# A change to a kernel

A Trainium2 kernel in raw Bass. Each change is traced through the code before it is run; then its result is given, and at the end why.

## The inputs

The reference program's inputs, by name, type and shape:

~~~text
x: float32 [50000, 256]
src: int32 [12500]
dst: int32 [12500]
edge_attr_256: float32 [12500, 256]
L0_gnn_W1: float32 [256, 512]
L0_gnn_b1: float32 [512]
L0_gnn_bn_gamma: float32 [512]
L0_gnn_bn_beta: float32 [512]
L0_gnn_W2: float32 [512, 256]
L0_gnn_b2: float32 [256]
L0_gnn_ln_w: float32 [256]
L0_gnn_ln_b: float32 [256]
L0_gnn_gn_w: float32 [256]
L0_gnn_gn_b: float32 [256]
L0_gnn_gn_ms: float32 [256]
L1_gnn_W: float32 [256, 256]
L1_gnn_M: float32 [256, 256]
~~~

## The kernel

This version passes the check below. Parts that the changes do not touch are left out, as marked.

~~~python
import concourse.bass as bass
from concourse import mybir
from contextlib import ExitStack
import math
FP32 = mybir.dt.float32
FP32R = mybir.dt.float32r
I32 = mybir.dt.int32
ALU = mybir.AluOpType
ACT = mybir.ActivationFunctionType
NODES, CH, HID, EDGES = 50000, 256, 512, 12500
P = 128
T = 4
GC = P * T
WHOLE = NODES // GC
NG = WHOLE + 1
LAST = (NODES - WHOLE * GC) // T
COLS = NG * T
UW, RU = 24, 8
# ... lines 19 to 21 left out
ET = -(-EDGES // EP)
EREST = EDGES - EP * (ET - 1)
ST = -(-EDGES // P)
SREST = EDGES - P * (ST - 1)
NO_ROW = 1 << 20
# ... lines 27 to 31 left out
def ring(at, size):
    k, u, r, n = at
    assert n % size == 0
    return u % size, r * (n // size) + u // size
def is_int(k):
    return isinstance(k, int)
def inside(at, n):
    return not is_int(at[0]) or 0 <= at[0] < n
def after(eng, sem, count):
    if not is_int(count) or count > 0:
        eng.wait_ge(sem, count)
def group_shape(k):
    return (LAST, T) if is_int(k) and k == NG - 1 else (P, T)
# ... lines 45 to 47 left out
def group_rows(table, k):
    return table[bass.ds(k * GC, columns(k)), :].rearrange("(p t) c -> p t c", t=T)
# ... lines 50 to 55 left out
def rounds(eng, step, steps, unroll, peel, flush):
    def one_round(i):
        for u in range(unroll):
            step((i * unroll + u, u, i, unroll))
    full = steps // unroll
    for i in range(min(peel, full)):
        one_round(i)
    if peel < full:
        with eng.Fori(peel, full) as i:
            one_round(i)
    for k in range(full * unroll, steps + flush):
        step((k, k % unroll, k // unroll, unroll))
GU, EU = 6, 6
# ... lines 69 to 90 left out
def gnn_kernel(nc, x, src, dst, edge_attr, W1, b1, bn_gamma, bn_beta, W2, b2, ln_w, ln_b,
               gn_w, gn_b, gn_ms, W, M, out):
    sum_table = nc.dram_tensor("sum_table", (ET * P, CH), FP32, kind="Internal").ap()
    id_table = nc.dram_tensor("id_table", (P * COLS, 1), I32, kind="Internal").ap()
# ... lines 95 to 99 left out
    x1_table = nc.dram_tensor("x1_table", (NODES, CH), FP32, kind="Internal").ap()
    x1d_table = nc.dram_tensor("x1d_table", (ET * P, CH), FP32, kind="Internal").ap()
    with ExitStack() as ctx:
        def sb(name, shape, dt=FP32, scope=ctx, side="left"):
            size = 4 * math.prod(shape[1:])
            return scope.enter_context(nc.sbuf_tensor(name, shape, dt, side=side, align_bytes=512 if size >= 512 else 64))
        weights = ctx.enter_context(ExitStack())
        phase = []
        def sem(name):
            phase.append(nc.alloc_semaphore(name))
            return phase[-1]
# ... lines 111 to 129 left out
        own_key = sb("own_key", [P, ET])
        prev_last = sb("prev_last", [P, ET])
        unsorted = sb("unsorted", [1, 1], I32)
# ... lines 133 to 139 stand in the diff
        bnA = sb("bnA", [P, HC])
        bnC = sb("bnC", [P, HC])
        yst = sb("yst", [P, KC, NG, 6])
# ... lines 143 to 148 left out
        def dst_columns(t):
            return dst_table[bass.ds(t * P, P)].rearrange("(a n) -> a n", a=1).broadcast_to([P, P])
# ... lines 151 to 158 left out
        ids_clear = sem("ids_clear")
# ... lines 160 to 188 left out
        h_done = sem("h_done")
        gram_done = sem("gram_done")
        sd_in = [sem(f"sd_in{s}") for s in range(EU)]
# ... lines 192 to 198 stand in the diff
        esd_done = sem("esd_done")
        erc_done = sem("erc_done")
        escaled = sem("escaled")
# ... lines 202 to 208 left out
        q_done = sem("q_done")
        corr_done = sem("corr_done")
        ones_made = sem("ones_made")
# ... lines 212 to 217 stand in the diff
        tot_ps = pair[0][:, 0, 0:CH]
        GH = 3
        with ExitStack() as scope, nc.Block() as block:
            zeros = sb("zeros", [P, 512], scope=scope)
            vec_rows = sb("vec_rows", [24, P], scope=scope)
            dst_f = sb("dst_f", [P, ET], scope=scope)
# ... lines 224 to 226 left out
            edge_id = sb("edge_id", [P, ET], I32, scope=scope)
            no_rows = sb("no_rows", [P, COLS], I32, scope=scope)
            src_rows = sb("src_rows", [ET, P], I32, scope=scope)
            dst_rows = sb("dst_rows", [ET, P], I32, scope=scope)
            next_rows = sb("next_rows", [ET, P], I32, scope=scope)
# ... lines 232 to 239 left out
            place = sb("place", [P, ST, 1], I32, scope=scope)
            edge_pairs = sb("edge_pairs", [P, ST, 2], I32, scope=scope)
# ... lines 242 to 244 left out
            chunk_i = sb("chunk_i", [P, CW], I32, scope=scope)
            keys = sb("keys", [P, CW], scope=scope)
            order_i = sb("order_i", [P, CW], I32, scope=scope)
# ... lines 248 to 275 left out
            def _(sp):
                def group(at):
# ... lines 278 to 283 left out
                    sp.dma_start(xr[0:p, s, 0:n, :], group_rows(x, k)).then_inc(x_in[s], 16)
                def edge(at):
# ... lines 286 to 298 left out
                    if inside(at, ET):
# ... lines 300 to 302 left out
                        sp.dma_start(sum_table[bass.ds(t * P, P), :], e_tot[:, s, 0:CH]).then_inc(sum_out[s], 16)
# ... lines 304 to 311 left out
                sp.dma_start(id_table.rearrange("(p t) a -> p (t a)", t=COLS), no_rows[:]).then_inc(ids_clear, 16)
# ... lines 313 to 315 left out
                unsorted_sp = sp.value_load(unsorted[0:1, 0:1], min_val=0, max_val=1)
# ... lines 317 to 331 left out
                sp.wait_ge(dst_out, 16)
                sp.wait_ge(index_made, 1)
                for k in range(GU, AHEAD):
# ... lines 335 to 342 stand in the diff
            @block.gpsimd
            def _(pool):
                pool.memset(hr[:, :, :, CH:CH + 1], 1.0)
# ... lines 346 to 348 left out
                def edge(t):
                    s = t % EU
                    after(pool, ehn_done, t - EU + 1)
                    pool.nop(nofuse=True)
                    pool.indirect_dma_start(e_s[:, s, :], None, x[:, :],
                                            bass.IndirectOffsetOnAxis(ap=index[:, t, 0:1], axis=0),
                                            bounds_check=NODES - 1, oob_is_err=False).then_inc(sd_in[s], 16)
                    pool.indirect_dma_start(e_d[:, s, :], None, x[:, :],
                                            bass.IndirectOffsetOnAxis(ap=index[:, t, 1:2], axis=0),
                                            bounds_check=NODES - 1, oob_is_err=False).then_inc(sd_in[s], 16)
# ... lines 359 to 361 left out
                    pool.indirect_dma_start(id_table[:, :],
                                            bass.IndirectOffsetOnAxis(ap=spot[:, t:t + 1], axis=0),
                                            index[:, t, 3:4], None,
                                            bounds_check=P * COLS - 1, oob_is_err=False).then_inc(id_out[s], 16)
# ... lines 366 to 371 left out
                with pool.If(pool.value_load(unsorted[0:1, 0:1], min_val=0, max_val=1) > 0):
                    pool.iota(order_i[:], [[1, CW]], base=0, channel_multiplier=0).then_inc(pool_consts, 1)
                    pool.memset(edge_pairs[:], NO_ROW).then_inc(pairs_clear, 1)
# ... lines 375 to 389 left out
                    def move(t, n):
                        if not is_int(t) or t > 0:
                            pool.wait_ge(attr_out, 16 * t)
                            pool.wait_ge(pairs_out, 32 * t)
                        pool.dma_start(attr_tile[0:n, :], edge_attr[bass.ds(t * P, n), :]).then_inc(attr_in, 16)
                        pool.tensor_copy(place_tile[:], place[:, bass.ds(t, 1), 0]).then_inc(tiles_set, 1)
                        pool.tensor_copy(pair_tile[:], edge_pairs[:, bass.ds(t, 1), :].rearrange("p a b -> p (a b)")
# ... lines 397 to 399 left out
                        pool.nop(nofuse=True)
                        where = bass.IndirectOffsetOnAxis(ap=place_tile[:, 0:1], axis=0)
                        pool.indirect_dma_start(sorted_attr[:, :], where, attr_tile[:], None,
                                                bounds_check=ST * P - 1, oob_is_err=False).then_inc(attr_out, 16)
                        for j, table in enumerate((sorted_src, sorted_dst)):
                            pool.indirect_dma_start(table[:, :], where, pair_tile[:, j:j + 1], None,
                                                    bounds_check=ST * P - 1, oob_is_err=False
# ... lines 407 to 412 left out
                    pool.wait_ge(pairs_out, 32 * ST)
                pool.wait_ge(index_made, 1)
                for t in range(ET):
                    edge(t)
# ... lines 417 to 423 stand in the diff
                    one = back(at, 1)
                    if inside(one, NG):
                        k = one[0]
                        s, _ = ring(one, GU)
                        p, n = group_shape(k)
# ... lines 429 to 433 left out
                    if inside(two, NG):
# ... lines 435 to 437 left out
                        p, n = group_shape(k)
                        act.wait_ge(nb_done, k + 1)
                        after(act, gram_done, k - GH + 1)
                        for j in range(n):
                            last = act.activation(hr[0:p, h, j, 0:CH], xr[0:p, s, j, :], ACT.Relu,
                                                  bias=nmr[0:p, bass.ds(k * T + j, 1)],
                                                  scale=rstd[0:p, bass.ds(k * T + j, 1)])
                        last.then_inc(h_done, 1)
                def carry(at, first):
# ... lines 447 to 451 left out
                    source = zeros[0:1, 0:CH] if first else tot_ps[0:1, :]
                    act.activation(e_hs[0:1, s, :], source, ACT.Copy).then_inc(carried, 1)
                def edge(at):
                    if is_int(at[0]) and at[0] == 4:
                        carry((0, 0, 0, EU), True)
                    five = back(at, 5)
                    if inside(five, ET):
                        t = five[0]
                        s, used = ring(five, EU)
# ... lines 461 to 497 left out
            def _(dve):
                def group(at):
                    if inside(at, NG):
                        k = at[0]
                        s, used = ring(at, GU)
                        p, n = group_shape(k)
                        dve.wait_ge(x_in[s], 16 * (used + 1))
# ... lines 505 to 508 left out
                    if inside(two, NG):
# ... lines 510 to 513 left out
                        dve.reciprocal(rstd[0:p, bass.ds(k * T, n)], sd[0:p, s, 0:n]).then_inc(rc_done, 1)
# ... lines 515 to 533 left out
                def edge(at):
                    if inside(at, ET):
                        t = at[0]
                        s, used = ring(at, EU)
                        dve.wait_ge(sd_in[s], 32 * (used + 1))
# ... lines 539 to 562 left out
                    three = back(at, 3)
                    if inside(three, ET):
                        t = three[0]
                        s, used = ring(three, EU)
                        dve.wait_ge(ehn_done, t + 1)
                        dve.wait_ge(ea_in[s], 48 * (used + 1))
                        dve.tensor_tensor(e_hs[:, s, :], e_hs[:, s, :], e_ea[:, s, :],
                                          ALU.add).then_inc(eadd_done, 1)
# ... lines 571 to 577 left out
                    if inside(three, ET):
                        t = three[0]
                        s, used = ring(three, EU)
# ... lines 581 to 587 left out
                    if inside(six, ET):
# ... lines 589 to 592 left out
                        dve.scalar_tensor_tensor(out=e_q[:, s, 0:CH + 1], in0=e_tot[:, s, 0:CH + 1],
                                                 scalar=once_last[:, bass.ds(t, 1)], in1=e_hd[:, s, 0:CH + 1], op0=ALU.mult,
                                                 op1=ALU.add).then_inc(q_done, 1)
# ... lines 596 to 598 left out
                dve.memset(no_rows[:], NO_ROW).then_inc(pads, 1)
# ... lines 600 to 609 left out
                dve.reduce_max(falls[:, P:P + 1], falls[:, 1:P], axis=mybir.AxisListType.X).then_inc(falls_made, 1)
                dve.wait_ge(falls_turned, 1)
                dve.reduce_max(any_fall[:], pair[1][0:1, 1, 0:ET], axis=mybir.AxisListType.X).then_inc(falls_made, 1)
# ... lines 613 to 615 left out
                with dve.If(dve.value_load(unsorted[0:1, 0:1], min_val=0, max_val=1) > 0):
# ... lines 617 to 623 left out
                    for c in range(SC):
# ... lines 625 to 630 left out
                        with dve.Fori(0, ST) as t:
                            done = c * ST * 3 + t * 3
                            dve.scalar_tensor_tensor(out=apart[:], in0=keys[:], scalar=key[:, bass.ds(t, 1)],
                                                     in1=order_f[:], op0=ALU.subtract,
                                                     op1=ALU.add).then_inc(steps_made, 1)
                            dve.wait_ge(steps_made, done + 1)
                            dve.tensor_scalar(apart[:], apart[:], edge_no[:, c, bass.ds(t, 1)], None,
                                              ALU.is_lt).then_inc(steps_made, 1)
                            dve.wait_ge(steps_made, done + 2)
                            dve.reduce_sum(counts[:, c, bass.ds(t, 1)], apart[:],
                                           axis=mybir.AxisListType.X).then_inc(steps_made, 1)
                            dve.wait_ge(steps_made, done + 3)
                    for c in range(1, SC):
                        dve.tensor_tensor(counts[:, 0, :], counts[:, 0, :], counts[:, c, :],
                                          ALU.add).then_inc(steps_made, 1)
# ... lines 646 to 657 left out
                dve.tensor_copy(dst_f[:], pair[1][:, 0, P:P + ET])
                dve.tensor_copy(next_f[:], pair[1][:, 0, 2 * P:2 * P + ET])
                dve.memset(prev_last[:, 0:1], -1.0)
# ... lines 661 to 667 stand in the diff
                dve.wait_ge(idx_chain, 3)
                dve.tensor_copy(carry_key[0:1, :], prev_last[0:1, :])
                dve.memset(own_key[0:1, :], -1.0)
                dve.tensor_scalar(key_tmp[:], last_of[:], -float(NO_ROW), float(NO_ROW), ALU.mult,
                                  ALU.add).then_inc(idx_chain, 1)
                dve.wait_ge(idx_chain, 4)
                dve.tensor_tensor(key_tmp[:], key_tmp[:], dst_f[:], ALU.add).then_inc(idx_chain, 1)
                dve.wait_ge(idx_chain, 5)
                dve.tensor_copy(index[:, :, 2], key_tmp[:])
                dve.wait_ge(pool_consts, 1)
                dve.tensor_copy(index[:, :, 3], edge_id[:])
                dve.tensor_scalar(real_edge[:], dst_f[:], float(NODES), 2.0, ALU.is_lt, ALU.mult).then_inc(idx_chain, 1)
# ... lines 680 to 685 left out
                node = index[:, :, 2]
                dve.tensor_scalar(parts[:, 0, :], node, 2, P - 1, ALU.logical_shift_right, ALU.bitwise_and)
                dve.tensor_scalar(parts[:, 1, :], node, 9, 2, ALU.logical_shift_right, ALU.logical_shift_left)
                dve.tensor_scalar(parts[:, 2, :], node, T - 1, None, ALU.bitwise_and)
                dve.tensor_scalar(parts[:, 3, :], node, 16, 16, ALU.logical_shift_right,
                                  ALU.logical_shift_left).then_inc(spot_parts, 1)
                dve.wait_ge(spot_parts, 1)
                dve.scalar_tensor_tensor(out=parts[:, 0, :], in0=parts[:, 0, :], scalar=float(COLS),
                                         in1=parts[:, 1, :], op0=ALU.mult, op1=ALU.add)
                dve.tensor_tensor(parts[:, 2, :], parts[:, 2, :], parts[:, 3, :], ALU.add).then_inc(spot_parts, 1)
                dve.wait_ge(spot_parts, 2)
# ... lines 697 to 702 stand in the diff
                dve.wait_ge(split_done, 1)
                dve.tensor_tensor(W1l[:], W1s[:], W1h[:].bitcast(FP32), ALU.subtract)
                dve.tensor_tensor(W2l[:], W2s[:], W2h[:].bitcast(FP32), ALU.subtract)
# ... lines 706 to 712 left out
            def _(pe):
# ... lines 714 to 718 left out
                def add(o, a, b):
                    return pe.matmul(o, a, b, start=False, stop=False, skip_group_check=True)
                def group(at):
# ... lines 722 to 726 left out
                    p, n = group_shape(k)
                    pe.wait_ge(h_done, k + 1)
                    for j in range(n):
                        h = hr[0:p, s, j, 0:CH + 1]
                        add(G[:, 0:CH + 1], h[:, 0:P], h)
                        last = add(G[:, CH + 1:CH + 2 + P], h[:, P:CH], h[:, P:CH + 1])
                    last.then_inc(gram_done, 1)
                def edge(at):
                    seven = back(at, 7)
                    if inside(seven, ET):
# ... lines 737 to 741 left out
                        add(B[1][:, 0:CH + 1], e_tot[:, s, P:CH], q).then_inc(corr_done, 1)
# ... lines 743 to 778 left out
        N = float(NODES)
        bn_ready = sem("bn_ready")
        NU = 4
        AU = 2
        KEPT = 2 * NU
        MOST = NG - 7
        NPEEL = KEPT // NU + 2
        kept = ctx.enter_context(ExitStack())
        xy_kept = sb("xy_kept", [P, KEPT, 2, T * CH], scope=kept)
        def stays(k):
            return is_int(k) and k < KEPT
        x2_in = [sem(f"x2_in{s}") for s in range(NU)]
# ... lines 791 to 798 stand in the diff
        h2_done = sem("h2_done")
        t2_made = sem("t2_made")
        th_kept = sem("th_kept")
# ... lines 802 to 810 left out
        with ExitStack() as scope, nc.Block() as block:
            xr = sb("xr2", [P, NU, T, CH], scope=scope)
# ... lines 813 to 817 left out
            Dm = r32[:].rearrange("p a b -> p (a b)")[:, 0:2 * CH]
            WT = r32[:].rearrange("p a b -> p (a b)")[:, 2 * CH:2 * CH + KC * HID].rearrange(
                "p (a b) -> p a b", a=KC)
# ... lines 821 to 827 stand in the diff
            def ybuf(k, s):
                return y_part(xy_kept[:, k, :, :]) if stays(k) else yr[:, s, :, :]
            @block.sync
            def _(sp):
                def step(at):
                    if inside(at, NG):
                        k = at[0]
                        s, used = ring(at, NU)
                        p, n = group_shape(k)
                        if is_int(k) and k < KEPT + NU:
                            after(sp, h2n_done, k - NU + 1)
                        else:
                            after(sp, xh_out[s], 16 * (used - KEPT // NU))
                        sp.dma_start(xbuf(k, s)[0:p, 0:n, :], group_rows(x, k)).then_inc(x2_in[s], 16)
                    three = back(at, 3)
                    if inside(three, NG) and not stays(three[0]):
                        k = three[0]
                        s, _ = ring(three, NU)
                        p, n = group_shape(k)
                        sp.wait_ge(xh2_done, k + 1)
                        sp.dma_start(xh_part(group_block(xy_table, k))[0:p, 0:n, :], xr[0:p, s, 0:n, :]).then_inc(xh_out[s], 16)
                    six = back(at, 6)
                    if inside(six, NG) and not stays(six[0]):
                        k = six[0]
                        s, _ = ring(six, AU)
# ... lines 853 to 864 stand in the diff
                    sp.wait_ge(xh_out[s], 16 * (-(-(NG - s) // NU) - KEPT // NU))
            @block.gpsimd
            def _(pool):
                def step(at):
                    if inside(at, NG):
                        k = at[0]
                        s, _ = ring(at, AU)
                        p, n = group_shape(k)
                        after(pool, t2_made, k - AU + 1)
                        pool.nop(nofuse=True)
                        pool.memset(ar[0:p, s, 0:n, :], 0.0)
# ... lines 876 to 883 stand in the diff
                                                    bounds_check=ET * P - 1, oob_is_err=False
                                                    ).then_inc(a2_in[s], 16)
                    two = back(at, 2)
                    if inside(two, NG):
                        k = two[0]
                        s, _ = ring(two, NU)
                        h, _ = ring(two, AU)
                        p, n = group_shape(k)
                        pool.wait_ge(h2n_done, k + 1)
                        pool.nop(nofuse=True)
                        pool.tensor_tensor(xbuf(k, s)[0:p, 0:n, :], xbuf(k, s)[0:p, 0:n, :], hr[0:p, h, 0:n, :],
                                           ALU.add).then_inc(xh2_done, 1)
                rounds(pool, step, WHOLE - 2, NU, NPEEL, NG - WHOLE + 2 + 2)
            @block.scalar
            def _(act):
                def norm(at):
# ... lines 900 to 902 left out
                    s, used = ring(at, NU)
                    h, _ = ring(at, AU)
                    p, n = group_shape(k)
                    def piece(j):
                        if j == 0:
                            act.wait_ge(x2_in[s], 16 * (used + 1))
                            after(act, h2_done, k - AU + 1)
                            after(act, xh2_done, k - AU + 1)
                        one = act.activation(hr[0:p, h, j, :], xbuf(k, s)[0:p, j, :], ACT.Relu,
                                             bias=nmr[0:p, bass.ds(k * T + j, 1)],
                                             scale=rstd[0:p, bass.ds(k * T + j, 1)])
# ... lines 914 to 925 left out
                def keep_y(at):
# ... lines 927 to 929 left out
                    s, used = ring(at, AU)
# ... lines 931 to 950 left out
                def step(at):
                    keep_y(back(at, 2))
                    keep_high(back(at, -1))
                    pieces = norm(back(at, -2))
                    for m in range(HC):
                        hidden(at, m)
                        for piece in (pieces[0:2], pieces[2:4], [], [])[m]:
                            piece()
# ... lines 959 to 973 left out
            def _(dve):
                def add(at):
# ... lines 976 to 978 left out
                    s, used = ring(at, AU)
                    p, n = group_shape(k)
                    dve.wait_ge(h2n_done, k + 1)
                    dve.wait_ge(a2_in[s], 16 * T * used + 16 * n)
                    dve.tensor_tensor(ar[0:p, s, 0:n, :], ar[0:p, s, 0:n, :], hr[0:p, s, 0:n, :],
                                      ALU.add).then_inc(h2_done, 1)
# ... lines 985 to 1030 left out
                def step(at):
                    stats(back(at, 2), 0)
                    keep_low(back(at, -1))
                    stats(back(at, 2), 1)
                    high(at, 0)
                    low(at, 0)
                    high(at, 1)
                    low(at, 1)
                    add(back(at, -2))
                    high(at, 2)
                    low(at, 2)
                    high(at, 3)
                    low(at, 3)
                    most(at)
# ... lines 1045 to 1073 left out
                dve.tensor_tensor(bnC[:], small[:, 7, :], betav, ALU.add).then_inc(bn_ready, 1)
# ... lines 1075 to 1079 left out
            def _(pe):
# ... lines 1081 to 1122 left out
                def step(at):
                    turn(back(at, -1))
                    for m in range(HC):
                        hidden(at, m)
                        output(back(at, 1), m)
# ... lines 1128 to 1143 left out
                turn((0, 0, 0, NU))
                pe.wait_ge(var_made, 1)
                rounds(pe, step, WHOLE - 2, NU, 1, NG - WHOLE + 2 + 1)
# ... lines 1147 to 1160 left out
        RL = 12
        OL = 4
        LEAD = 10
        ALL = NG
        def skipped(s):
            return 1 if s < KEPT else 0
# ... lines 1167 to 1174 stand in the diff
        st3_done = sem("st3_done")
        var3_done = sem("var3_done")
        sd3_done = sem("sd3_done")
# ... lines 1178 to 1192 left out
        with ExitStack() as scope, nc.Block() as block:
            xyr = sb("xyr", [P, RL - KEPT, 2, T * CH], scope=scope)
            gr = sb("gr", [P, 2, KC, GC], scope=scope)
            x1r = sb("x1r", [P, RU, T, CH], scope=scope)
# ... lines 1197 to 1203 stand in the diff
            r3 = sb("r3", [P, RU, T], scope=scope)
            n3 = sb("n3", [P, RU, T], scope=scope)
            def xy_slot(s):
                return xy_kept[:, s, :, :] if s < KEPT else xyr[:, s - KEPT, :, :]
            def after_load(eng, k, s, used):
                if not stays(k):
                    both = 16 if is_int(k) and k == NG - 1 else 0
                    eng.wait_ge(xy_in[s], 16 * (used + 1 - skipped(s)) + both)
            @block.sync
            def _(sp):
                def load(at):
# ... lines 1215 to 1218 left out
                    p, n = group_shape(k)
                    c = columns(k)
                    if not (is_int(k) and k < RL):
                        sp.wait_ge(x1_done, k - RL + 1)
                        sp.wait_ge(g_done, k - RL + 1)
                    here = group_block(xy_table, k)
                    if is_int(k) and k == NG - 1:
                        sp.dma_start(xh_part(xy_slot(s))[0:p, 0:n, :], xh_part(here)[0:p, 0:n, :]).then_inc(xy_in[s], 16)
                        sp.dma_start(y_part(xy_slot(s))[:, :, 0:c], y_part(here)[:, :, 0:c]).then_inc(xy_in[s], 16)
# ... lines 1228 to 1233 stand in the diff
                        s, _ = ring(two, RU)
                        p, n = group_shape(k)
                        sp.wait_ge(x1_done, k + 1)
                        sp.dma_start(group_rows(x1_table, k), x1r[0:p, s, 0:n, :]).then_inc(x1_out[s], 16)
                    ahead = back(at, -LEAD)
                    if not is_int(ahead[0]) or ahead[0] >= RL:
                        load(ahead)
                    late = back(at, 8)
                    if inside(late, NG):
                        k = late[0]
                        s, _ = ring(late, OL)
                        p, n = group_shape(k)
                        sp.wait_ge(o_done, k + 1)
                        sp.dma_start(group_rows(out, k), orr[0:p, s, 0:n, :]).then_inc(o_out[s], 16)
# ... lines 1248 to 1290 stand in the diff
                for t in range(EARLY):
                    pool.indirect_dma_start(early_rows(t), None, x1_table[:, :],
# ... lines 1293 to 1298 stand in the diff
                    if inside(at, NG):
                        k = at[0]
                        s, used = ring(at, RL)
                        f, _ = ring(at, 2)
                        m = columns(k)
                        after_load(act, k, s, used)
# ... lines 1305 to 1310 left out
                    three = back(at, 3)
                    if inside(three, NG):
                        k = three[0]
                        s, _ = ring(three, RU)
                        p, n = group_shape(k)
                        act.wait_ge(var3_done, k + 1)
                        after(act, rc3_done, k - RU + 1)
# ... lines 1318 to 1330 left out
                    if inside(four, NG):
                        k = four[0]
                        s, _ = ring(four, RU)
                        f, _ = ring(four, 2)
                        p, n = group_shape(k)
                        act.wait_ge(nb3_done, k + 1)
                        after(act, h1t_made, k - 1)
                        for j in range(n):
                            last = act.activation(h1r[0:p, f, j, :], x1r[0:p, s, j, :], ACT.Relu,
# ... lines 1340 to 1346 left out
                rounds(act, step, NG, UW, ALL, 6)
            @block.vector
            def _(dve):
                def step(at):
                    one = back(at, 1)
                    if inside(one, NG):
                        k = one[0]
                        s, used = ring(one, RL)
                        b, bused = ring(one, RU)
                        p, n = group_shape(k)
                        after_load(dve, k, s, used)
# ... lines 1358 to 1364 stand in the diff
                                          flat(pair[0][:, :, :], p, n), ALU.add).then_inc(x1_done, 1)
                    four = back(at, 4)
                    if inside(four, NG):
                        k = four[0]
                        s, _ = ring(four, RU)
                        p, n = group_shape(k)
                        dve.wait_ge(sd3_done, k + 1)
                        after(dve, h1_done, k - RU + 1)
                        dve.reciprocal(r3[0:p, s, 0:n], sd[0:p, s, 0:n]).then_inc(rc3_done, 1)
                    two = back(at, 2)
                    if inside(two, NG):
                        k = two[0]
                        s, _ = ring(two, RU)
                        p, n = group_shape(k)
                        dve.wait_ge(x1_done, k + 1)
                        for j in range(n):
                            last = dve.bn_stats(st6[0:p, s, j, :], x1r[0:p, s, j, :])
                        last.then_inc(st3_done, 1)
                    if inside(four, NG):
                        k = four[0]
                        s, _ = ring(four, RU)
                        p, n = group_shape(k)
# ... lines 1387 to 1390 left out
                    three = back(at, 3)
                    if inside(three, NG):
                        k = three[0]
                        s, _ = ring(three, RU)
                        p, n = group_shape(k)
                        after(dve, sd3_done, k - RU + 1)
# ... lines 1397 to 1402 left out
                    if inside(seven, NG):
                        k = seven[0]
                        s, used = ring(seven, OL)
# ... lines 1406 to 1409 left out
                        dve.scalar_tensor_tensor(out=flat(orr[:, s, :, :], p, n), in0=flat(pair[2][:, :, :], p, n),
                                                 scalar=0.0, in1=flat(x1r[:, b, :, :], p, n),
                                                 op0=ALU.max, op1=ALU.add).then_inc(o_done, 1)
# ... lines 1413 to 1423 left out
                dve.scalar_tensor_tensor(out=E, in0=row[13], scalar=early, in1=y_parts[:, :, 1, 0],
                                         op0=ALU.mult, op1=ALU.add).then_inc(mu_in, 1)
# ... lines 1426 to 1436 left out
                dve.tensor_tensor(row[2], row[1], V, ALU.add).then_inc(vg_in, 1)
# ... lines 1438 to 1449 left out
                dve.tensor_tensor(row[9], row[9], row[8], ALU.add).then_inc(v2_made, 1)
# ... lines 1451 to 1458 left out
                dve.tensor_tensor(gnQ[:], row[11], gnbv, ALU.add).then_inc(gn_ready, 1)
                rounds(dve, step, NG, UW, ALL, 7)
            @block.tensor
            def _(pe):
                def step(at):
                    if inside(at, NG):
                        k = at[0]
                        s, _ = ring(at, 2)
                        p, n = group_shape(k)
                        pe.wait_ge(g_done, k + 1)
                        after(pe, x1_done, k)
                        for j in range(n):
                            for c in range(KC):
                                last = pe.transpose(tile_of(pair[0], j)[0:p, c * P:(c + 1) * P],
                                                    gr[:, s, c, j * p:j * p + p], ident[:])
                        last.then_inc(gt_made, 1)
                        if is_int(k) and k < 6:
                            turn_over(pe, bank[0][:, :], 1)
                    five = back(at, 5)
                    if inside(five, NG):
                        k = five[0]
                        s, _ = ring(five, 2)
                        p, n = group_shape(k)
                        pe.wait_ge(h1_done, k + 1)
                        after(pe, h1t_kept, k)
                        for c in range(KC):
                            for j in range(n):
                                last = pe.transpose(pair[1][:, c, j * p:j * p + p],
                                                    h1r[0:p, s, j, c * P:(c + 1) * P], ident[0:p, 0:p])
                        last.then_inc(h1t_made, 1)
                    six = back(at, 6)
                    if inside(six, NG):
                        k = six[0]
                        s, _ = ring(six, 2)
                        p, n = group_shape(k)
                        pe.wait_ge(h1t_kept, k + 1)
                        after(pe, o_done, k)
                        for j in range(n):
                            for c in range(KC):
                                last = pe.matmul(tile_of(pair[2], j)[0:p, :], h1T[:, s, c, j * p:j * p + p],
                                                 Ws[:, c, :], start=c == 0, stop=c == KC - 1)
                        last.then_inc(u_made, 1)
# ... lines 1501 to 1513 left out
        XU = 28
# ... lines 1515 to 1533 left out
        with ExitStack() as scope, nc.Block() as block:
# ... lines 1535 to 1557 left out
            def _(sp):
                def step(at):
                    t = at[0]
                    s, _ = ring(at, XH)
                    after(sp, sel4_done, t - XH + 1)
                    sp.nop(nofuse=True)
                    sp.dma_start(e_bc[:, s, :], dst_columns(t)).then_inc(bc4_in[s], 16)
                    load_targets(back(at, -2))
                def load_targets(at):
# ... lines 1567 to 1573 left out
                    sp.dma_start(e_d[:, s, :], x1d_table[bass.ds(t * P, P), :]).then_inc(d4_in[s], 16)
# ... lines 1575 to 1578 left out
            def _(pool):
                def gather(t):
# ... lines 1581 to 1583 left out
                    pool.indirect_dma_start(source_rows(s), None, x1_table[:, :],
                                            bass.IndirectOffsetOnAxis(ap=index[:, t, 0:1], axis=0),
                                            bounds_check=NODES - 1, oob_is_err=False).then_inc(s4_in[s], 16)
                def scatter(t):
# ... lines 1588 to 1590 left out
                    pool.indirect_dma_start(out[:, :], bass.IndirectOffsetOnAxis(ap=index[:, t, 2:3], axis=0),
                                            e_o[:, s, :], None, bounds_check=NODES - 1,
                                            oob_is_err=False).then_inc(o4_out[s], 16)
# ... lines 1594 to 1601 left out
            def _(act):
                def step(at):
                    one = back(at, 1)
                    if inside(one, ET):
                        t = one[0]
                        s, _ = ring(one, XU)
                        act.wait_ge(var4_done, t + 1)
                        after(act, rc4_done, t - XU + 1)
                        act.activation(esd[:, s, :], emv[:, s, :, 1], ACT.Sqrt, bias=eps[:]).then_inc(sd4_done, 1)
                    four = back(at, 4)
                    if inside(four, ET):
                        t = four[0]
                        s, _ = ring(four, XH)
                        act.wait_ge(hT4_made, t + 1)
                        after(act, u4_made, t - XH + 1)
                        act.activation(e_hT[:, s, :, :].rearrange("p a b -> p (a b)"), hT_ps4[ring(four, 2)[0]],
                                       ACT.Copy).then_inc(hT4_kept, 1)
                    two = back(at, 2)
                    if inside(two, ET):
                        t = two[0]
                        s, _ = ring(two, XU)
                        h, _ = ring(two, XH)
                        act.wait_ge(nb4_done, t + 1)
                        after(act, sum4_made, t - XH + 1)
                        after(act, hT4_made, t - XH + 1)
                        act.activation(e_hs[:, h, :], source_rows(s), ACT.Relu,
                                       bias=enb[:, s, 0:1], scale=er[:, s, 0:1])
                        act.activation(e_hd[:, h, :], e_d[:, s, :], ACT.Relu,
                                       bias=enb[:, s, 1:2], scale=er[:, s, 1:2]).then_inc(hn4_done, 1)
                rounds(act, step, ET, XU, 2, 4)
            @block.vector
            def _(dve):
                def step(at):
                    if inside(at, ET):
                        t = at[0]
                        s, used = ring(at, XU)
                        dve.wait_ge(d4_in[s], 16 * (used + 1))
                        if not is_early(t):
                            dve.wait_ge(s4_in[s], 16 * (used if s < EARLY else used + 1))
# ... lines 1641 to 1688 left out
                    if inside(six, ET):
                        t = six[0]
                        s, used = ring(six, XU)
                        dve.wait_ge(u4_made, t + 1)
                        after(dve, o4_out[s], 16 * used)
                        dve.scalar_tensor_tensor(out=e_o[:, s, :], in0=u_ps[ring(six, 2)[0]], scalar=0.0, in1=e_d[:, s, :],
                                                 op0=ALU.max, op1=ALU.add).then_inc(o4_done, 1)
                rounds(dve, step, ET, XU, 2, 6)
            @block.tensor
            def _(pe):
                def step(at):
                    three = back(at, 3)
                    if inside(three, ET):
                        t = three[0]
                        s, _ = ring(three, XH)
                        pe.wait_ge(hn4_done, t + 1)
                        pe.wait_ge(sel4_done, t + 1)
                        after(pe, sum4_kept, t - 1)
                        for c in range(KC):
                            last = pe.matmul(sT_ps[ring(three, 2)[0]][:, c * P:(c + 1) * P], e_hs[:, s, c * P:(c + 1) * P],
                                             e_sel[:, s, :], start=True, stop=True)
                        last.then_inc(sum4_made, 1)
                        after(pe, hT4_kept, t - 1)
                        for c in range(KC):
                            last = pe.transpose(hT_ps4[ring(three, 2)[0]][:, c * P:(c + 1) * P],
                                                e_hd[:, s, c * P:(c + 1) * P], ident[:])
                        last.then_inc(hT4_made, 1)
                    five = back(at, 5)
                    if inside(five, ET):
                        t = five[0]
                        s, _ = ring(five, XH)
                        pe.wait_ge(hT4_kept, t + 1)
                        pe.wait_ge(sum4_kept, t + 1)
                        after(pe, o4_done, t - 1)
                        parts = [(e_hT, Ws, c) for c in range(KC)] + [(e_sT, Ms, c) for c in range(KC)]
                        for i, (a, w, c) in enumerate(parts):
                            last = pe.matmul(u_ps[ring(five, 2)[0]], a[:, s, c, :], w[:, c, :],
                                             start=i == 0, stop=i == len(parts) - 1)
                        last.then_inc(u4_made, 1)
# ... lines 1728 to 1747 left out
~~~

## The check

Each version is built for the chip and then run in the instruction-level simulator with its race detector on. The run must end, and the outputs must be finite and agree with the reference within bounds. A version can fail by a data race, a semaphore race, a deadlock, NaN or inf, wrong values, a read of memory that it has not written, or a refusal by the build. The simulator fills memory that was never written with NaN and refuses most reads of bytes that still belong to an earlier tile.

## Change 1, to the kernel above

~~~diff
--- before.py
+++ after.py
@@ -133,7 +133,8 @@
         index = sb("index", [P, ET, 4], I32)
         rstd = sb("rstd", [P, NG * T])
         nmr = sb("nmr", [P, NG * T])
-        ids = sb("ids", [P, 4 * UW * T + RU * T], I32)
+        ids = sb("ids", [P, COLS], I32)
+        groups_up = sb("groups_up", [1, ET], I32)
         sums = sb("sums", [P, 4])
         mh = sb("mh", [P, 2])
         small = sb("small", [P, 16, 4])
@@ -192,7 +193,6 @@
         ea_in = [sem(f"ea_in{s}") for s in range(EU)]
         id_out = [sem(f"id_out{s}") for s in range(EU)]
         sum_out = [sem(f"sum_out{s}") for s in range(EU)]
-        ids_set = sem("ids_set")
         ids_in = sem("ids_in")
         est_done = sem("est_done")
         evar_done = sem("evar_done")
@@ -212,6 +212,7 @@
         index_made = sem("index_made")
         spots_made = sem("spots_made")
         spot_parts = sem("spot_parts")
+        groups_listed = sem("groups_listed")
         split_loaded = sem("split_loaded")
         split_done = sem("split_done")
         G, B = bank[0], (bank[1], pair[2][:, 1, :])
@@ -335,8 +336,7 @@
                     group((k, k % GU, k // GU, GU))
                 mixed_rounds(sp, group, edge, 0, 8)
                 sp.wait_ge(ids_clear, 16)
-                sp.wait_ge(ids_set, 1)
-                sp.dma_start(ids[:, 0:COLS], id_table.rearrange("(p t) a -> p (t a)", t=COLS)).then_inc(ids_in, 16)
+                sp.dma_start(ids[:], id_table.rearrange("(p t) a -> p (t a)", t=COLS)).then_inc(ids_in, 16)
                 sp.wait_ge(ids_in, 16)
                 for s in range(EU):
                     sp.wait_ge(sum_out[s], 16 * (-(-(ET - s) // EU)))
@@ -417,7 +417,6 @@
                 pool.wait_ge(loaded, 16 * 2)
                 for s in range(EU):
                     pool.wait_ge(id_out[s], 16 * (-(-(ET - s) // EU)))
-                pool.memset(ids[:, COLS:], NO_ROW).then_inc(ids_set, 1)
             @block.scalar
             def _(act):
                 def group(at):
@@ -661,7 +660,7 @@
                 dve.tensor_copy(prev_last[:, 1:ET], pair[1][:, 1, 0:ET - 1]).then_inc(idx_chain, 1)
                 dve.wait_ge(idx_chain, 1)
                 dve.tensor_copy(index[:, :, 0], src_f[:])
-                dve.tensor_copy(index[:, :, 1], dst_f[:])
+                dve.tensor_scalar(index[:, :, 1], dst_f[:], float(NODES - 1), None, ALU.min)
                 dve.tensor_tensor(last_of[:], dst_f[:], next_f[:], ALU.not_equal).then_inc(idx_chain, 1)
                 dve.tensor_copy(carry_key[:], dst_f[:])
                 dve.tensor_copy(own_key[:], dst_f[:]).then_inc(idx_chain, 1)
@@ -697,6 +696,13 @@
                 dve.tensor_tensor(spot[:], parts[:, 0, :], parts[:, 2, :], ALU.add).then_inc(spots_made, 1)
                 for k in range(2, GU):
                     group((k, k, 0, GU))
+                dve.memset(groups_up[:, ET - 1:ET], NG - 1)
+                dve.tensor_copy(groups_up[:, 0:ET - 1], prev_last[0:1, 1:ET]).then_inc(groups_listed, 1)
+                dve.wait_ge(groups_listed, 1)
+                dve.tensor_scalar(groups_up[:, 0:ET - 1], groups_up[:, 0:ET - 1], 9, None,
+                                  ALU.logical_shift_right).then_inc(groups_listed, 1)
+                dve.wait_ge(groups_listed, 2)
+                dve.tensor_scalar(groups_up[:], groups_up[:], float(RU + 1), float(RU + NG), ALU.add, ALU.min)
                 dve.wait_ge(split_loaded, 32)
                 dve.tensor_copy(W1h[:], W1s[:])
                 dve.tensor_copy(W2h[:], W2s[:]).then_inc(split_done, 1)
@@ -791,8 +797,6 @@
         a2_in = [sem(f"a2_in{s}") for s in range(AU)]
         y_out = [sem(f"y_out{s}") for s in range(AU)]
         xh_out = [sem(f"xh_out{s}") for s in range(NU)]
-        blank_made = sem("blank_made")
-        slots_clear = sem("slots_clear")
         a2_clear = sem("a2_clear")
         h2n_done = sem("h2n_done")
         xh2_done = sem("xh2_done")
@@ -821,7 +825,6 @@
             rH = sb("rH", [P, 2, HC, GC], FP32R, scope=scope)
             rL = sb("rL", [P, 2, HC, GC], FP32R, scope=scope)
             yr = sb("yr", [P, AU, KC, GC], scope=scope)
-            blank = sb("blank", [P, CH], scope=scope)
             idx = sb("idx2", [P, AU, T], I32, scope=scope)
             def xbuf(k, s):
                 return xh_part(xy_kept[:, k, :, :]) if stays(k) else xr[:, s, :, :]
@@ -853,12 +856,7 @@
                         n = columns(k)
                         sp.wait_ge(y_kept, k + 1)
                         sp.dma_start(y_part(group_block(xy_table, k))[:, :, 0:n], yr[:, s, :, 0:n]).then_inc(y_out[s], 16)
-                    if inside(at, ET):
-                        if is_int(at[0]) and at[0] == 0:
-                            sp.wait_ge(blank_made, 1)
-                        sp.dma_start(x1d_table[bass.ds(at[0] * P, P), :], blank[:]).then_inc(slots_clear, 16)
                 rounds(sp, step, WHOLE - 2, NU, NPEEL, NG - WHOLE + 2 + 6)
-                sp.wait_ge(slots_clear, 16 * ET)
                 for s in range(AU):
                     sp.wait_ge(y_out[s], 16 * (-(-(NG - s) // AU) - KEPT // AU))
                 for s in range(NU):
@@ -876,8 +874,6 @@
                         pool.tensor_copy(idx[0:p, s, 0:n], ids[0:p, bass.ds(k * T, n)]).then_inc(a2_clear, 1)
                         pool.wait_ge(a2_clear, k + 1)
                         pool.nop(nofuse=True)
-                        if is_int(k) and k == 1:
-                            pool.memset(blank[:], 0.0).then_inc(blank_made, 1)
                         for j in range(n):
                             pool.indirect_dma_start(ar[0:p, s, j, :], None, sum_table[:, :],
                                                     bass.IndirectOffsetOnAxis(ap=idx[0:p, s, j:j + 1], axis=0),
@@ -1167,8 +1163,9 @@
         xy_in = [sem(f"xy_in{s}") for s in range(RL)]
         x1_out = [sem(f"x1_out{s}") for s in range(RU)]
         o_out = [sem(f"o_out{s}") for s in range(OL)]
-        xd_out = [sem(f"xd_out{s}") for s in range(RU)]
-        slot_set = sem("slot_set")
+        TU = 4
+        targets_in = [sem(f"targets_in{s}") for s in range(TU)]
+        targets_out = [sem(f"targets_out{s}") for s in range(TU)]
         g_done = sem("g_done")
         gt_made = sem("gt_made")
         x1_done = sem("x1_done")
@@ -1197,7 +1194,7 @@
             h1r = sb("h1r", [P, 2, T, CH], scope=scope)
             h1T = sb("h1T", [P, 2, KC, GC], scope=scope)
             orr = sb("orr", [P, OL, T, CH], scope=scope)
-            slot = sb("slot", [P, UW // RU, RU * T], I32, scope=scope)
+            target_rows = sb("target_rows", [P, TU, CH], scope=scope)
             st6 = sb("st6_3", [P, RU, T, 6], scope=scope)
             mv = sb("mv_3", [P, RU, T, 2], scope=scope)
             sd = sb("sd_3", [P, RU, T], scope=scope)
@@ -1228,6 +1225,10 @@
                     else:
                         sp.dma_start(xy_slot(s), here).then_inc(xy_in[s], 16)
                 def step(at):
+                    if is_int(at[0]) and at[0] == NG + 5:
+                        for s in range(RU):
+                            sp.wait_ge(x1_out[s], 16 * (-(-(NG - s) // RU)))
+                        sp.nop(nofuse=True).then_inc(x1_done, RU)
                     two = back(at, 2)
                     if inside(two, NG):
                         k = two[0]
@@ -1248,43 +1249,29 @@
                 for k in range(KEPT, RL):
                     load((k, k, 0, UW))
                 rounds(sp, step, WHOLE - LEAD, UW, ALL, LEAD + NG - WHOLE + 9)
-                for s in range(RU):
-                    sp.wait_ge(x1_out[s], 16 * (-(-(NG - s) // RU)))
-                    sp.wait_ge(xd_out[s], 16 * sum(group_shape(k)[1] for k in range(s, NG, RU)))
                 for s in range(OL):
                     sp.wait_ge(o_out[s], 16 * (-(-(NG - s) // OL)))
             @block.gpsimd
             def _(pool):
-                def set_slots(r, part):
-                    first = r * UW + part * RU
-                    if is_int(r) and first >= NG:
-                        return
-                    for s in range(RU):
-                        after(pool, xd_out[s], 16 * T * (3 * r - 2 + part))
+                def fetch(t):
+                    s = t % TU
+                    up = pool.value_load(groups_up[0:1, t:t + 1], min_val=RU + 1, max_val=RU + NG)
+                    pool.wait_ge(x1_done, up)
+                    after(pool, targets_out[s], 16 * (t // TU))
                     pool.nop(nofuse=True)
-                    pool.tensor_copy(slot[:, part, :], ids[:, bass.ds(first * T, RU * T)]
-                                     ).then_inc(slot_set, 1)
-                def step(at):
-                    k, u, r, _ = at
-                    if u in (3, 11):
-                        set_slots(r, u // RU + 1)
-                    if u == 19:
-                        set_slots(r + 1, 0)
-                    if not inside(at, NG):
-                        return
-                    s, _ = ring(at, RU)
-                    part = u // RU
-                    p, n = group_shape(k)
-                    pool.wait_ge(slot_set, 3 * r + 1 + part)
-                    pool.wait_ge(x1_done, k + 1)
+                    pool.indirect_dma_start(target_rows[:, s, :], None, x1_table[:, :],
+                                            bass.IndirectOffsetOnAxis(ap=index[:, t, 1:2], axis=0),
+                                            bounds_check=NODES - 1, oob_is_err=False).then_inc(targets_in[s], 16)
+                def put(t):
+                    s = t % TU
+                    pool.wait_ge(targets_in[s], 16 * (t // TU + 1))
                     pool.nop(nofuse=True)
-                    for j in range(n):
-                        pool.indirect_dma_start(x1d_table[:, :],
-                                                bass.IndirectOffsetOnAxis(ap=slot[0:p, part, s * T + j:s * T + j + 1], axis=0),
-                                                x1r[0:p, s, j, :], None, bounds_check=ET * P - 1,
-                                                oob_is_err=False).then_inc(xd_out[s], 16)
-                set_slots(0, 0)
-                rounds(pool, step, NG, UW, ALL, 0)
+                    pool.dma_start(x1d_table[t * P:(t + 1) * P, :], target_rows[:, s, :]).then_inc(targets_out[s], 16)
+                for t in range(ET + 2):
+                    if t < ET:
+                        fetch(t)
+                    if t >= 2:
+                        put(t - 2)
                 for s in range(RU):
                     pool.wait_ge(x1_out[s], 16 * (-(-(NG - s) // RU)))
                 pool.nop(nofuse=True)
@@ -1293,6 +1280,8 @@
                                             bass.IndirectOffsetOnAxis(ap=index[:, t, 0:1], axis=0),
                                             bounds_check=NODES - 1, oob_is_err=False).then_inc(early_in, 16)
                 pool.wait_ge(early_in, 16 * EARLY)
+                for s in range(TU):
+                    pool.wait_ge(targets_out[s], 16 * (-(-(ET - s) // TU)))
             @block.scalar
             def _(act):
                 def step(at):
@@ -1358,7 +1347,6 @@
                         xh = xh_part(xy_slot(s))
                         dve.wait_ge(gt_made, k + 1)
                         after(dve, x1_out[b], 16 * bused)
-                        after(dve, xd_out[b], 16 * T * bused)
                         after(dve, h1_done, k - RU + 1)
                         after(dve, o_done, k - RU + 1)
                         dve.tensor_tensor(flat(x1r[:, b, :, :], p, n), flat(xh, p, n),
~~~

### Trace

1. The diff, in order.
- `ids` shrinks to `[P, COLS]`; `groups_up` `[1, ET]` I32 is new.
- Semaphore `ids_set`, its wait and the tail memset of `ids` go; the `ids` load covers the whole tile.
- `groups_listed` is new.
- `index[:, :, 1]` becomes `min(dst_f, NODES - 1)`.
- Vector instructions build `groups_up`.
- `blank`, `blank_made`, `slots_clear` and the zero fill of `x1d_table` go.
- `xd_out` and `slot_set` become `targets_in` and `targets_out`, with `TU = 4`; `slot` becomes `target_rows`.
- Sync adds 8 to `x1_done` at step `NG + 5`; its `x1_out` and `xd_out` tail waits go.
- GpSimd gathers from `x1_table` and stores to `x1d_table`, replacing the scatter from `x1r`.
- GpSimd waits for `targets_out` at the end; Vector drops its `xd_out` wait.

2. Sizes. `GC` = 512, `WHOLE` = 97, `NG` = 98, `COLS` = 392. The old `ids` held 384 + 32 = 416 columns. Is a column past 391 still read? The second block reads `ids[0:p, bass.ds(k * T, n)]`, at most 388 to 391. The wider reader `set_slots` is removed. All 392 columns come from the load, which still follows `ids_clear` and, on the printed lines, the same earlier work. This closes.

3. `groups_up`. The memset sets column `ET - 1` to 97, and the copy takes `prev_last[0:1, 1:ET]`, the last key of tiles 0 to `ET - 2`. The shift by 9 gives a group number; `groups_listed` reaches 1 before it and 2 before the add and min. Column `ET - 1` is not shifted, and becomes min(97 + 9, 106) = 106. A last key of 5000 gives 9 + 9 = 18. The memset precedes the signalled copy on the same in-order queue. The final write is read only in the third block, after the first one has ended. The destination differs from the source in dtype only, and no same-engine read is left without a wait.

4. What does a count of g + 9 mean? Vector's increment for group g + 8 follows `after(dve, x1_out[b], 16 * bused)`. For group 17, b = 1 and `bused` = 2, so the stores of groups 1 and 9 into `x1_table` have landed. Hence `x1_done` = 18 implies that groups 0 to 9 are stored. That suits a tile whose greatest row lies in group 9. For rows at or below the tile's last key the wait is enough.

5. End of the count. Vector gives 98. Sync's rounds run to 87 + 20 = 107, that is to step 106, all unrolled because `ALL` = 98 exceeds the 3 full rounds. Step 103 therefore exists as an integer. By step 99 Sync has waited for `x1_done` = 98 and issued the last store; at step 103 it waits for every `x1_out`, then the `nop` adds 8, giving 106. Could that increment meet a smaller wait early? It follows all 98 Vector increments through Sync's own wait, so no count below 98 can be met by it. The Trainium skill's PSUM page warns that a trailing `nop` does not show completion of engine work; here the preceding semaphore waits show completion, so the warning does not bite.

6. Deadlock. Vector no longer waits on GpSimd in this phase, and ahead of its `nop` Sync's step 103 waits only for its own stores. GpSimd's first fetch can wait on Vector without holding it. `put(t - 2)` follows `fetch(t)`; `fetch(4)` needs `targets_out[0]` = 16, from `put(0)`, issued in trip 2. `fetch(5)` needs `put(1)`, issued in trip 3. The last puts, `ET - 2` and `ET - 1`, fall in the two extra trips. No cycle is found.

7. `target_rows`. Each gather should write all 128 partitions, or a skipped row would go into `x1d_table` with its old bytes. With `bounds_check=NODES - 1` the clamp brings every index into range. `put` waits for 16 × (use + 1), so the data has landed, and a slot's reuse waits for its store. The buffer side closes.

8. Which rows are not real edges? `ET = -(-EDGES // EP)` stands beside `ST = -(-EDGES // P)`, so tiles hold `EP` edges, a number distinct from `P`. Row 0 is the carry row: `carry` writes `e_hs[0:1, s, :]`, `carry_key[0:1, :]` is overwritten with `prev_last`, and `own_key[0:1, :]` with -1. The exact fill of `dst_f` row 0 is in left-out lines. The printed lines show that keys at or above `NODES` mark rows without an edge: `real_edge` tests `dst_f < NODES`, and the old gathers used `oob_is_err=False`. If row 0 held an ordinary key, it would pass the `real_edge` test. A marker in row 0 of every tile is one possible reading, a guess.

9. What does the clamp do with such a row? With a marker in row 0 of every tile, `index[0, t, 1]` would become 49999 for every t. In the first block this reads `x`, which is an input and complete; `e_hs` row 0 comes from `carry`, and the scatter uses `index[:, t, 2]`, still out of range. Nothing is harmed there.

10. In the third block the source is `x1_table`. Tile 0 has a last key near the low end of the nodes; with a last key in group 0 or 1 the wait is 9 or 10. At that point groups 0 or 1 are surely stored, while row 49999 belongs to group 97. Sync issues that group's store at step 99, after `x1_done` = 98. Between `fetch(0)` on GpSimd and that store there is no wait in either direction: Vector's `xd_out` wait, the only path by which GpSimd could hold the later groups, has gone, and Sync does not wait for `targets_in`. With a marker in row 0, the read and the write of row 49999 in DRAM would be unordered.

11. Is it saved by the wait of any tile? Only tiles whose last key lies in group 97, with waits of 106, are ordered after that store. With a marker in row 0, nearly all of the earlier tiles would be exposed. On a schedule where such a gather ran first, the bytes would also be unwritten. Row 0 is never scattered to `out`, but such an access would itself be faulty. Besides that, the gather names the whole of `x1_table` while later groups are being stored, so a detector that goes by the operand's extent would see the same conflict.

12. Remaining changes. Removing the zero fill leaves `x1d_table` fully covered by `put`, 128 rows per tile. Non-last edges now carry their true row instead of zeros, and only `index[:, t, 2]` rows reach `out`. The early gathers still wait for all `x1_out`. The end of the block waits for each `targets_out`. These close.

13. Weighing. The counts, rings and end of the phase hold for real edges. Carry rows, if they hold a marker, send early gathers to row 49999, unordered with Sync's last store. The forecast is a data race on `x1_table`; an unwritten read or NaN from the same access is the second possibility. The unseen fill of row 0 leaves some chance of a pass.

Verdict before the run: it fails with a data race (chance of passing: 21 in 100).

### Result

The version failed with a data race.

~~~text
RaceCondition: Single-core race (core 0)
READ(id_table) without proper synchronization with prior op WRITE(id_table) that updates id_out2 to 272, but this READ only waited on id_out2 >= 256. Both are SDMA packets (numbered per (queue, engine) ring, over the whole run, in the order their producers registered them): prior is packet #296 on SWDGE queue 0 (qPoolDynamic) engine 0; current is packets on HWDGE queue of SP (qSPDynamicHW) engines 0,1,2,3,4,5,6,7,8,9,10,11,12,13,14,15 (#405 on engine 0): different DMA queues, and nothing but a waited semaphore orders packets across queues. Remedy: wait the earlier DMA's semaphore before issuin [cut]
Prior Instruction I-2064 :  PL DMACopy out=[dt.int32@id_table_set:[[1, 50176], [1, 1]]] in=[dt.int32@index_set+395:[[396, 128], [1, 1]], dt.int32@spot_set+98:[[99, 128], [1, 1]], R[Pool_val_50175_2062]] queue=qPoolDynamic mode=Copy oob_is_err=False cce_op=AluOpType.bypass single_packet=False ant_dge_precooked=False  update:S[id_out2]+=16
Current Instruction I-840 :  SP DMACopy wait:S[ids_clear]>=16 out=[dt.int32@ids_set:[[392, 128], [1, 392]]] in=[dt.int32@id_table_set:[[392, 128], [1, 392]]] queue=qSPDynamicHW mode=Copy oob_is_err=True cce_op=AluOpType.bypass single_packet=False ant_dge_precooked=True  update:S[ids_in]+=16
~~~

## Trying a fix

The read is Sync's load of `id_table` into `ids`, I-840. The prior write is GpSimd's indirect scatter I-2064, whose increment takes `id_out2` to 272; the read's order reaches only 256. The message is cut inside its remedy. The offset 98 in `spot` makes it tile 98, the last: slot 2, seventeenth use, 17 × 16 = 272. Formerly GpSimd waited for every `id_out[s]` and then made the tail memset that raised `ids_set`. Deleting `sp.wait_ge(ids_set, 1)` with that memset removed Sync's only full order after the scatters. A repair must supply that order; Sync can wait for the same totals directly, without reviving the memset. Step 10 also suspects clamped carry rows of gathering row 49999 early. If their fill is a marker, index 0 keeps them inside stored group 0. If their fill is a marker, which is likely, index 0 keeps them inside stored group 0.

~~~diff
--- before.py
+++ after.py
@@ -337,4 +337,6 @@
                 mixed_rounds(sp, group, edge, 0, 8)
                 sp.wait_ge(ids_clear, 16)
+                for s in range(EU):
+                    sp.wait_ge(id_out[s], 16 * (-(-(ET - s) // EU)))
                 sp.dma_start(ids[:], id_table.rearrange("(p t) a -> p (t a)", t=COLS)).then_inc(ids_in, 16)
                 sp.wait_ge(ids_in, 16)
@@ -668,4 +670,5 @@
                 dve.tensor_copy(carry_key[0:1, :], prev_last[0:1, :])
                 dve.memset(own_key[0:1, :], -1.0)
+                dve.memset(index[0:1, :, 1], 0)
                 dve.tensor_scalar(key_tmp[:], last_of[:], -float(NO_ROW), float(NO_ROW), ALU.mult,
                                   ALU.add).then_inc(idx_chain, 1)
~~~

All 99 scatters are counted in full before the load, slot 2 at 272, and GpSimd can issue them without that load, so no cycle arises. The row 0 memset follows `idx_chain` = 3, after the clamp's write, and the least fetch wait, 9, already covers group 0. The open risks are the left-out use of carry rows, and a detector that takes each gather as reading all of `x1_table` while later groups are stored. A pass is the likelier outcome. Chance of passing: 72 in 100.

The patched version passed the check.

The pass bears out the missing order on `id_table`. Sync's wait for the six full totals cures that race; it was not run on a chip. `dve.memset(index[0:1, :, 1], 0)` rests on a guess at the left-out fill of row 0 and was not tested alone, so its need is unproven. Nothing of the change is taken back. GpSimd could instead keep its `id_out` waits and signal Sync after them, as `ids_set` did.

## Why change 1 failed

The deciding rule is in the message and, in substance, on the Trainium skill's DMA page: across different DMA queues, nothing but a waited semaphore, at its full count, orders one DMA's writes before another's reads. Before the change `ids_set` carried that completion to Sync at second hand. GpSimd's own waits stayed, but told Sync nothing, and `ids_clear` covers only the initial fill. A chip may therefore load stale `NO_ROW` entries and miss sums; not run.

The trace in hindsight. The outcome was reached by a wrong cause: the trace blamed `x1_table`, the message names `id_table`.

Step 2 holds the error that decided the run: "still follows `ids_clear` and, on the printed lines, the same earlier work". `ids_set` had stood behind the waits on all six `id_out` semaphores, and with it Sync lost the order after the last scatters: the message shows the load ordered only after 256 of the 272 on `id_out2`.

Steps 8 to 11 rest on a guess about the left-out fill of `dst_f` row 0. The failing run stopped at `id_table`, and the patched version puts index 0 in that row, so neither run shows whether row 49999 was gathered early. Step 11 is also wrong that only tiles with waits of 106 are ordered after Sync's last store: Vector brings `x1_done` only to 98 and Sync's `nop` adds 8 at once, so every wait from 99 up, for last keys in groups 90 to 97, is met only after all the stores have landed.

To carry over. When a change deletes a semaphore because its instruction is no longer needed, list the waits that stood before that instruction on its engine, and check that each consumer of the semaphore still gets those completions, especially between DMAs on different queues.
